# A change to a kernel

A Trainium2 kernel in Tile. Each change is traced through the code before it is run; then its result is given, and at the end why.

## The inputs

From the reference program:

~~~python
kernel_name = 'mk_gnn_ffn_d4_gnn_r8_32a928'
~~~

The reference program's inputs, by name, type and shape:

~~~text
x: float32 [256, 768]
src: int32 [4096]
dst: int32 [4096]
edge_type_3: int32 [4096]
L0_gnn_query_embs: float32 [8, 64, 768]
L0_gnn_W_rel1: float32 [3, 768, 768]
L0_gnn_W_root1: float32 [768, 768]
L0_gnn_b1: float32 [768]
L0_gnn_W_rel2: float32 [3, 768, 768]
L0_gnn_W_root2: float32 [768, 768]
L0_gnn_b2: float32 [768]
L0_gnn_Wg: float32 [768, 1536]
L0_gnn_bg: float32 [768]
L0_gnn_Wq: float32 [768, 1536]
L0_gnn_bq: float32 [768]
L0_ffn_g1: float32 [768]
L0_ffn_b1: float32 [768]
L0_ffn_g2: float32 [768]
L0_ffn_b2: float32 [768]
L0_ffn_Wr: float32 [768]
L0_ffn_br: float32 []
L0_ffn_Wq: float32 [768, 768]
L0_ffn_bq: float32 [768]
L0_ffn_Wk: float32 [768, 768]
L0_ffn_bk: float32 [768]
L0_ffn_Wv: float32 [768, 768]
L0_ffn_bv: float32 [768]
L0_ffn_Wo: float32 [768, 768]
L0_ffn_bo: float32 [768]
L0_ffn_Wm: float32 [768, 768]
L0_ffn_bm: float32 [768]
L0_ffn_W1: float32 [768, 384]
L0_ffn_bf1: float32 [384]
L0_ffn_W2: float32 [384, 768]
L0_ffn_bf2: float32 [768]
L1_gnn_W1: float32 [768, 1024]
L1_gnn_a_src1: float32 [4, 256]
L1_gnn_a_dst1: float32 [4, 256]
L1_gnn_b1: float32 [1024]
L1_gnn_g1: float32 [1024]
L1_gnn_be1: float32 [1024]
L1_gnn_Wr1: float32 [768, 1024]
L1_gnn_br1: float32 [1024]
L1_gnn_W2: float32 [1024, 768]
L1_gnn_a_src2: float32 [1, 768]
L1_gnn_a_dst2: float32 [1, 768]
L1_gnn_b2: float32 [768]
L1_gnn_g2: float32 [768]
L1_gnn_be2: float32 [768]
L1_gnn_Wr2: float32 [1024, 768]
L1_gnn_br2: float32 [768]
L1_ffn_Wr: float32 [8, 768]
L1_ffn_Wi: float32 [8, 384, 768]
L1_ffn_bi: float32 [8, 384]
L1_ffn_Wo: float32 [8, 768, 384]
L1_ffn_bo: float32 [8, 768]
L2_gnn_W1: float32 [1024, 768]
L2_gnn_att_src1: float32 [8, 128]
L2_gnn_att_dst1: float32 [8, 128]
L2_gnn_b1: float32 [1024]
L2_gnn_W2: float32 [768, 1024]
L2_gnn_att_src2: float32 [1, 768]
L2_gnn_att_dst2: float32 [1, 768]
L2_gnn_b2: float32 [768]
L2_ffn_gate_w: float32 [8, 768]
L2_ffn_gate_b: float32 [8]
L2_ffn_W1: float32 [8, 768, 768]
L2_ffn_B1: float32 [8, 768]
L2_ffn_W3: float32 [8, 768, 768]
L2_ffn_B3: float32 [8, 768]
L2_ffn_W2: float32 [8, 384, 768]
L2_ffn_B2: float32 [8, 768]
L2_ffn_Ws1: float32 [768, 768]
L2_ffn_Bs1: float32 [768]
L2_ffn_Ws3: float32 [768, 768]
L2_ffn_Bs3: float32 [768]
L2_ffn_Ws2: float32 [384, 768]
L2_ffn_Bs2: float32 [768]
L3_gnn_W: float32 [64, 64]
L3_gnn_attn_l: float32 [1, 12, 64]
L3_gnn_attn_r: float32 [1, 12, 64]
L3_gnn_W_res: float32 [64, 64]
L3_ffn_W_qkv: float32 [2304, 768]
L3_ffn_b_qkv: float32 [2304]
L3_ffn_W_gate: float32 [8, 768]
L3_ffn_b_gate: float32 [8]
L3_ffn_A: float32 [8, 16, 768]
L3_ffn_B_lora: float32 [8, 2304, 16]
L3_ffn_W_proj: float32 [768, 768]
L3_ffn_b_proj: float32 [768]
~~~

## The kernel

This version passes the check below. Parts that the changes do not touch are left out, as marked.

~~~python
from contextlib import ExitStack
import concourse.bass as bass
import concourse.tile as tile
from concourse import mybir
from concourse._compat import with_exitstack
from concourse.masks import make_identity
F32 = mybir.dt.float32
BF16 = mybir.dt.bfloat16
F16 = mybir.dt.float16
I32 = mybir.dt.int32
AF = mybir.ActivationFunctionType
OP = mybir.AluOpType
# ... lines 13 to 15 left out
P = 128
N = 256
# ... lines 18 to 22 left out
NB, LQ = 8, 64
RING, PIECE = 8, 3 * D
NPB = N // NB
EPS = 1e-5
BIG = 1e30
# ... lines 28 to 35 left out
COL_AT = {}
# ... lines 37 to 41 left out
SMALL_AT = {}
# ... lines 43 to 47 left out
def graph_ffn_stack_kernel(ctx: ExitStack, tc: tile.TileContext, a: dict, out: bass.AP):
    nc = tc.nc
    const = ctx.enter_context(tc.tile_pool(name="const", bufs=1))
    small = ctx.enter_context(tc.tile_pool(name="small", bufs=2))
    wpool = ctx.enter_context(tc.tile_pool(name="weights", bufs=RING))
    psum = ctx.enter_context(tc.tile_pool(name="psum", bufs=1, space=bass.MemoryType.PSUM))
    psacc = ctx.enter_context(tc.tile_pool(name="psacc", bufs=2, space=bass.MemoryType.PSUM))
    turn, side = [0], [0]
    def one_bank(tag, name):
        return psum.tile([P, 512], F32, tag=tag, name=name, bufs=2 if tag == "al" else 1)
    def bank(name="ps"):
        turn[0] += 1
        return one_bank(("al", "sd", "al", "qy")[turn[0] % 4], name)
    def side_bank(name):
        side[0] += 1
        return one_bank("sd" if side[0] % 3 == 1 else "al", name)
    def acc2(name="acc"):
        return psacc.tile([P, 2, 512], F32, tag="acc", name=name)
    def st(shape, name, dtype=F32, bufs=2):
        return small.tile(shape, dtype, tag=name, name=name, bufs=bufs)
# ... lines 68 to 77 left out
    def mm_t(ps, w, lo, xT, kcs, start=True, stop=True, fixed=False):
# ... lines 79 to 93 left out
    for i, n in enumerate(("src", "dst", "edge_type_3")):
# ... lines 95 to 99 left out
    def col(name, i):
        at = COL_AT[name] + i
        return cols[:, at:at + 1]
    qcols = const.tile([P, 2, KD], F32, name="qcols")
    for i, n in enumerate(("L0_ffn_bq", "L3_ffn_b_qkv")):
        nc.vector.tensor_scalar(qcols[:, i, :], cols[:, COL_AT[n]:COL_AT[n] + KD], QSCALE, None, op0=OP.mult)
    ident = const.tile([P, P], F32, name="ident")
    make_identity(nc, ident)
# ... lines 108 to 110 left out
    pin = tc.keep_in_program_order
    def moments(src, d, c, fixed=False, begin=None):
# ... lines 113 to 116 left out
        for j in range(2):
            if begin is not None:
# ... lines 119 to 130 left out
    def norm_fixed(src, dst, d, c, spread, g=None, b=None, then=None):
# ... lines 132 to 134 left out
        for j in range(2):
            hs = slice(j * w, (j + 1) * w)
            if g is None:
# ... lines 138 to 142 left out
            if then is not None:
                then(j)
    def norm(src, dst, d, c, g=None, b=None, spread=None):
        mv, rs = spread or spread_of(src, d, c)
        nc.vector.reciprocal(rs, rs)
        if g is None:
# ... lines 149 to 155 left out
    def turn_blocks(src, dst, c, ks, step=3, func=AF.Copy):
        for k in ks:
            ps = bank("ps_tr")[:, :step * P].rearrange("p (k n) -> p k n", k=step)
            for j in range(step):
                nc.tensor.transpose(ps[:, j, :], src[:, c, (k + j) * P:(k + j + 1) * P], ident)
            nc.scalar.activation(dst[:, k:k + step, c * P:(c + 1) * P], ps, func)
    def rank_mask(v, n, k, name):
        gt = st([P, NC, n, n], f"gt{n}")
        eq = st([P, NC, n, n], f"eq{n}")
        other = v[:, :, None, :].to_broadcast([P, NC, n, n])
        own = v[:, :, :, None].to_broadcast([P, NC, n, n])
        nc.vector.tensor_tensor(gt, other, own, OP.is_gt)
        nc.vector.tensor_tensor(eq, other, own, OP.is_equal)
        nc.vector.tensor_tensor(eq, eq, tri[:, None, :n, :n].to_broadcast([P, NC, n, n]), OP.mult)
# ... lines 170 to 175 left out
    def softmax8(v):
        m = st([P, NC], "sm_m")
        nc.vector.tensor_reduce(m, v, AX.X, OP.max)
        nc.vector.tensor_tensor(v, v, m[:, :, None].to_broadcast([P, NC, 8]), OP.subtract)
        nc.scalar.activation(v, v, AF.Exp)
    def normalize8(v):
# ... lines 182 to 184 left out
        nc.vector.tensor_tensor(v, v, s[:, :, None].to_broadcast([P, NC, 8]), OP.mult)
# ... lines 186 to 188 left out
        ps = bank("ps_router")
# ... lines 190 to 196 left out
    def attention(pool, qT, kT, v, ctxT):
        def weigh(hp):
            acc = acc2("lg_acc")
            lg = acc.rearrange("p j (c n) -> p j c n", c=NC)
            for c in range(NC):
                for j in range(2):
                    r = slice(j * 64, (j + 1) * 64)
                    nc.tensor.matmul(lg[:, j, c, :], qT[r, hp, c * P:(c + 1) * P], kT[r, hp, :], start=True, stop=True)
# ... lines 205 to 217 left out
        def mix(hp, pr):
            pt = pool.tile([P, 2, NC, N], F32, tag="at_pt", name="at_pt", bufs=2)
            for j in range(2):
                ps = bank("ps_pt").rearrange("p (k n) -> p k n", k=NC)
                for k in range(NC):
                    for c in range(NC):
                        nc.tensor.transpose(ps[:, k, c * P:(c + 1) * P], pr[:, j, c, k * P:(k + 1) * P], ident)
                (nc.vector.tensor_copy if j == 0 else nc.scalar.copy)(pt[:, j, :, :], ps)
# ... lines 226 to 231 left out
            nc.scalar.copy(ctxT[:, hp, :], ps)
        ahead = [weigh(0), weigh(1)]
        for hp in range(KD):
            mix(hp, ahead.pop(0))
            if hp + 2 < KD:
                ahead.append(weigh(hp + 2))
    def dots(pool, a2, xl, c, H, C, ws, heads):
        for h in heads:
            for w, r in enumerate(ws):
# ... lines 241 to 243 left out
    def gat(pool, xl, H, C, a2, cnt, neg, clamp, post, by_pair, ready=None, spread=None, fill=None, depth=6):
        heads = range(0, H, 2)
        units = [(h, d) for h in heads for d in range(NC)] if by_pair else [(h, d) for d in range(NC) for h in heads]
# ... lines 247 to 249 left out
        def source(h, d):
            if h in spreads:
                return
            if ready is not None:
                ready(h)
            spreads[h] = ps = one_bank("al", "ps_row").rearrange("p (k n) -> p k n", k=2)
            if spread is not None:
                spread(h, w, ps)
                return
            for j in range(w):
                for c in range(NC):
                    pin(nc.tensor.matmul(ps[:, j, c * P:(c + 1) * P], a2[:, 0, c, h + j:h + j + 1].to_broadcast([P, P]), ident,
# ... lines 262 to 269 left out
        def least(h, d):
            z = zs[h, d]
            m = st([P, 2], "gat_m", bufs=5)
            for j in range(w):
                pin(nc.vector.tensor_tensor_reduce(z[:, j, :], z[:, j, :], neg[:, d, :], -1.0, 3e38, OP.add, OP.min,
# ... lines 275 to 279 left out
        def counted(h, d):
# ... lines 281 to 283 left out
            for j in range(w):
                pin(nc.vector.tensor_tensor_reduce(z[:, j, :], z[:, j, :], cnt[:, d, :], 1.0, 0.0, OP.mult, OP.add,
                                                   accum_out=rs[d][:, h + j:h + j + 1]))
        def turn(h, d):
            tps[h, d] = ps = one_bank("sd" if units.index((h, d)) % 2 else "qy", "ps_pt").rearrange(
                "p (h s n) -> p h s n", h=2, s=NC)
            for j in range(w):
                for s in range(NC):
                    pin(nc.tensor.transpose(ps[:, j, s, :], zs[h, d][:, j, s * P:(s + 1) * P], ident))
        def keep(h, d):
            pts[h, d] = pt = pool.tile([P, 2, NC, P], F32, tag="gat_pt", name="gat_pt", bufs=3)
            pin(nc.scalar.copy(pt[:, :w], tps[h, d][:, :w]))
        def mix(h, d):
            if d not in accs:
                accs[d] = acc2("gat_acc")
            for lo in range(h * C, (h + w) * C, wide):
                i, at, j = lo // half, lo % half, lo // C - h
                for s in range(NC):
                    pin(nc.tensor.matmul(accs[d][:, i, at:at + wide], pts[h, d][:, j, s, :], xl[:, s, lo:lo + wide],
                                         start=s == 0, stop=s == NC - 1))
            if by_pair and (h + w) % (H // 2) == 0:
                due.append((d, range(h + w - H // 2, h + w)))
            elif not by_pair and h + w == H:
                due.append((d, range(H)))
# ... lines 308 to 312 left out
        ms, n = {}, len(units)
        for t in range(-3, n + 3):
            now, due = due, []
            if t + 3 < n:
                source(*units[t + 3])
            if 0 <= t + 2 < n:
                summed(*units[t + 2])
            if 0 <= t < n:
                ms[t] = least(*units[t])
                exps(*units[t], ms[t])
            if 0 <= t + 1 < n:
                leaky(*units[t + 1])
            if 0 <= t - 2 < n:
                keep(*units[t - 2])
            if 0 <= t - 1 < n:
                counted(*units[t - 1])
                turn(*units[t - 1])
            for args in now:
                settle(*args)
            if fill is not None:
                fill()
            if 0 <= t - 2 < n:
                mix(*units[t - 2])
        for args in due:
            settle(*args)
    def scaled(dst, acc, r, C, H, hs, d, plus):
# ... lines 339 to 342 left out
        for h in hs:
            i, at, s = h * C // half, h * C % half, slice(h * C, (h + 1) * C)
            pin(nc.vector.scalar_tensor_tensor(dst[:, d, s], acc[:, i, at:at + C], r[:, h:h + 1], plus[:, s],
                                               op0=OP.mult, op1=OP.add))
    def products(w, xT, kcs, m, put):
        h = m // 2
        for c in range(NC):
            acc = acc2("side_acc")
# ... lines 351 to 356 left out
    held = ctx.enter_context(tc.tile_pool(name="keep", bufs=1, space=bass.MemoryType.DRAM))
    def bias_store(pool, name, n, w):
        at, m = COL_AT[name], w * 8 * n
        ps = bank("ps_b")
        nc.tensor.transpose(ps[:m, :P], cols[:, at:at + m], ident)
# ... lines 362 to 386 left out
    with tc.tile_pool(name="g0", bufs=1) as g0, tc.tile_pool(name="g0t", bufs=2) as g0t, \
            tc.tile_pool(name="g0s", bufs=3) as g0s, tc.tile_pool(name="g0w", bufs=5) as g0w:
# ... lines 389 to 399 left out
        def z_of(w, hT, z, c, i, fixed=False):
            ps = acc2("ps_z")[:, 0, :384] if fixed else bank("ps_z")[:, :384]
# ... lines 402 to 406 left out
            nc.scalar.copy(z[:, c, i * 384:(i + 1) * 384], ps)
        ws = [load_w(a["L0_gnn_W_rel1"][r], "w_rel") for r in range(NREL)]
        w_root = load_w(a["L0_gnn_W_root1"], "w_root")
        qT = g0.tile([P, KD, NB * LQ], F32, name="qT")
        nc.sync.dma_start(qT, a["L0_gnn_qT"].rearrange("(c p) n -> p c n", p=P))
# ... lines 412 to 417 left out
        with tc.tile_pool(name="graph", bufs=1) as gp, tc.tile_pool(name="onehot", bufs=5) as oh:
# ... lines 419 to 430 left out
            accs = [acc2(f"cnt_acc{s}") for s in range(NC)]
            last = NE // P - 1
            for e in range(NE // P):
                src1 = oh.tile([P, N], BF16, name="src1")
                nc.vector.tensor_scalar(src1, iota_h[:, :N], idf[:, 0, e:e + 1], None, op0=OP.is_equal)
                key1 = oh.tile([P, NREL * N], BF16, name="key1")
                nc.vector.tensor_scalar(key1, iota_h, key[:, e:e + 1], None, op0=OP.is_equal)
# ... lines 438 to 448 left out
            deg = acc2("deg")
# ... lines 450 to 465 left out
            for d in range(NC):
                for s in range(NC):
                    nc.tensor.transpose(ps[:, d, s * P:(s + 1) * P], allT[:, s, d * P:(d + 1) * P], ident)
# ... lines 469 to 475 left out
        sela = gt.tile([P, 8, LQ], BF16, name="sela")
        selb = gt.tile([P, 2, 8, LQ], BF16, name="selb")
        nc.vector.tensor_copy(sela[0:64], ident[0:64, None, 0:64].to_broadcast([64, 8, LQ]))
        nc.vector.tensor_copy(sela[64:P], ident[64:P, None, 64:P].to_broadcast([64, 8, LQ]))
        id16 = ident[64:P, 64:P].rearrange("p (t n) -> p t n", t=4)
# ... lines 481 to 483 left out
        for i in range(2):
            nc.vector.tensor_copy(selb[0:64, i], ident[0:64, None, 0:64].to_broadcast([64, 8, LQ]))
            nc.vector.tensor_copy(selb[64:P, i], nodes[64:P, i * 8:(i + 1) * 8, None].to_broadcast([64, 8, LQ]))
        steps, pending = [0], []
        def later(n, *fns):
            pending.append((steps[0] + n, fns))
# ... lines 490 to 495 left out
        def split3(ps, name, then):
            t = g0s.tile([P, 576], F32, tag="stg", name=name)
            parts = t.bitcast(BF16).rearrange("p (s d) -> p s d", s=3)
            later(0, lambda: pin(nc.scalar.copy(parts[:, 0, :], ps)))
            later(1, lambda: pin(nc.vector.tensor_tensor(ps, ps, parts[:, 0, :], OP.subtract)))
            later(6, lambda: pin(nc.scalar.copy(parts[:, 1, :], ps)))
            later(7, lambda: pin(nc.vector.tensor_tensor(parts[:, 2, :], ps, parts[:, 1, :], OP.subtract)))
            later(7, lambda: then(parts))
        def q_terms(w, c, i):
            fs = slice(i * 384, (i + 1) * 384)
            ps = side_bank("ps_qg")[:, :384]
            for k in range(KD):
                pin(nc.tensor.matmul(ps, qT[:, k, c * P:(c + 1) * P], w(k, i * 384, (i + 1) * 384),
# ... lines 509 to 544 left out
        def alpha_nodes(w, hT, c):
            al_ps[c] = [one_bank("al", "ps_alpha")[:, :384] for _ in range(2)]
            for i in range(2):
                for k in range(KD):
                    pin(nc.tensor.matmul(al_ps[c][i], hT[:, k, c * P:(c + 1) * P], w(k, i * 384, (i + 1) * 384),
                                         start=k == 0, stop=False))
                    yield
        blended = set()
        def z_beside(w, hT, c, i, put):
            ps = one_bank("sd", "ps_z")[:, :384]
            for k in range(KD):
                while (c, k // 2) not in blended:
                    yield
                pin(nc.tensor.matmul(ps, hT[:, k, c * P:(c + 1) * P], w(k, i * 384, (i + 1) * 384),
                                     start=k == 0, stop=k == KD - 1))
                if k == KD - 1:
                    later(1, lambda: put(i, ps))
                yield
        def put_here(z):
            return lambda i, ps: pin(nc.scalar.copy(z[:, i * 3:(i + 1) * 3, :], ps.rearrange("p (o n) -> p o n", o=3)))
        def put_away(stored):
            def put(i, ps):
                t = g0s.tile([P, 576], F32, tag="stg", name="z_half")[:, :384]
                pin(nc.scalar.copy(t, ps))
                nc.sync.dma_start(stored[i], t)
            return put
        summed = {}
        def pause(n):
            for _ in range(n):
                yield
        def alpha_gates(w, qiT, c, first=0, last=KD):
            for f in range(first, last):
                while not all((b, f) in summed and steps[0] >= summed[b, f] + 5 for b in range(c * 4, c * 4 + 4)):
                    yield
                for i in range(2):
                    pin(nc.tensor.matmul(al_ps[c][i], qiT[:, f, c * P:(c + 1) * P], w(f, i * 384, (i + 1) * 384),
                                         start=False, stop=f == KD - 1))
                    yield
        def blend(hT, qiT, nT, qy, c):
            cs = slice(c * P, (c + 1) * P)
            als = []
            def take():
                for i in range(2):
                    als.append(g0s.tile([P, 576], F32, tag="stg", name="al")[:, :384])
# ... lines 589 to 598 stand in the diff
                    tag = "sd" if c == 0 or t == 0 else "al"
                    sg.append(one_bank(tag, "ps_blend")[:, :256].rearrange("p (k n) -> p k n", k=2))
                    for k in range(2):
                        o = t * 2 + k
                        pin(nc.tensor.transpose(sg[0][:, k, :], als[o // 3][:, (o % 3) * P:(o % 3 + 1) * P], ident))
                    pin(nc.scalar.activation(th, qiT[:, ks, cs], AF.Tanh))
                def weigh(t=t, th=th, old=old, new=new, sg=sg):
                    pin(nc.vector.tensor_tensor(new, th, old, OP.subtract))
                    for k in range(2):
                        pin(nc.scalar.activation(sg[0][:, k, :], sg[0][:, k, :], AF.Sigmoid,
                                                 bias=col("L0_gnn_bq", t * 2 + k)))
                def mix(th=th, old=old, new=new, sg=sg, t=t):
                    pin(nc.vector.tensor_tensor(th, sg[0], new, OP.mult))
                    pin(nc.vector.tensor_tensor(new, th, old, OP.add))
                    blended.add((c, t))
                later(first + gap * t, turn_up)
                later(first + gap * t + (c == 0), weigh)
                later(first + gap * t + 2 * (c == 0), mix)
            return iter(())
        def residual(hT, c):
            acc = acc2("ps_h")
            for o in range(KD):
                pin(nc.tensor.transpose(acc[:, o // 3, o % 3 * P:(o % 3 + 1) * P], hT[:, o, c * P:(c + 1) * P], ident))
            def take(j):
                xs = x[:, c, j * 384:(j + 1) * 384]
                pin(nc.vector.tensor_tensor(xs, acc[:, j, :384], xs, OP.add))
            return take
        def run(*gens):
            for g in gens:
                for _ in g:
                    steps[0] += 100
                    flush()
                steps[0] += 100
                flush()
        def chained(*makers):
            for make in makers:
                yield from make()
        z0 = None
        for layer in range(2):
            summed.clear()
            blended.clear()
            bias = ("L0_gnn_b1", "L0_gnn_b2")[layer]
            if layer == 0:
                run(q_terms(w_gb, 0, 0), q_terms(w_gb, 0, 1))
            gT = feature_tile("gT")
            for o in range(KD):
                ps = bank("ps_rgcn")[:, :N]
                mm_t(ps, w_root, o * P, hT, KD, stop=False)
                for r in range(NREL):
                    for s in range(NC):
                        z = zs[r][:, s, o * P:(o + 1) * P] if z0 is None or r or s else z0[:, o, :]
# ... lines 650 to 652 left out
            wa = load_w(a["L0_gnn_WqAT"], "w_qa")
            wb = load_w(a["L0_gnn_WqBT"], "w_qb")
            qiT = g0.tile([P, KD, N], F32, tag="qiT", name="qiT")
            nT = feature_tile("nT")
            qy = one_bank("qy", "ps_qy")
            if layer == 0:
                ws = [load_w(a["L0_gnn_W_rel2"][r], "w_rel") for r in range(NREL)]
                z0, z1 = qiT[:, :, :P], dram.tile([2, P, 384], F32, tag="z1", name="z1", bufs=1)
                run(q_terms(w_gb, 1, 0))
                side[0] = 0
                beside = chained(lambda: q_terms(w_gb, 1, 1), lambda: node_terms(w_ga, gT, 1, 0),
                                 lambda: q_terms(w_gb, 2, 0), lambda: q_terms(w_gb, 3, 0),
                                 lambda: node_terms(w_ga, gT, 1, 1), lambda: q_terms(w_gb, 2, 1),
                                 lambda: q_terms(w_gb, 3, 1), lambda: pause(2), lambda: alpha_nodes(wa, gT, 0),
                                 lambda: alpha_gates(wb, qiT, 0), lambda: blend(gT, qiT, nT, qy, 0),
                                 lambda: pause(2), lambda: alpha_nodes(wa, gT, 1),
                                 lambda: z_beside(ws[0], nT, 0, 0, put_here(z0)), lambda: alpha_gates(wb, qiT, 1, 0, 1),
                                 lambda: z_beside(ws[0], nT, 0, 1, put_here(z0)), lambda: alpha_gates(wb, qiT, 1, 1, 2),
                                 lambda: z_beside(ws[1], nT, 0, 0, put_away(z1)), lambda: alpha_gates(wb, qiT, 1, 2, 3),
                                 lambda: z_beside(ws[1], nT, 0, 1, put_away(z1)), lambda: alpha_gates(wb, qiT, 1, 3))
            else:
                run(node_terms(w_ga, gT, 1, 0))
                side[0] = 0
                beside = chained(lambda: node_terms(w_ga, gT, 1, 1), lambda: pause(10), lambda: alpha_nodes(wa, gT, 0),
                                 lambda: alpha_gates(wb, qiT, 0), lambda: blend(gT, qiT, nT, qy, 0),
                                 lambda: pause(3), lambda: alpha_nodes(wa, gT, 1), lambda: alpha_gates(wb, qiT, 1))
            def form(b, f):
                fs = slice(f * P, (f + 1) * P)
                g = wtile("gate", (NPB, LQ))
                for u in range(2):
                    acc = acc2("gate_acc")
                    for i in range(2):
                        pin(nc.tensor.matmul(acc[:, i, :], ga[:, b, fs], sela, start=True, stop=False))
                        pin(nc.tensor.matmul(acc[:, i, :], gb[0:112, u, b, fs], selb[0:112, i], start=False, stop=True))
                    steps[0] += 1
                    next(beside, None)
                    if layer == 0 and u and n >= half * KD - 2:
                        next(beside, None)
                    flush()
                    pin(nc.scalar.activation(g[:, u * 16:(u + 1) * 16, :].rearrange("p n l -> p (n l)"),
                                             acc.rearrange("p a n -> p (a n)"), AF.Sigmoid, bias=bg[:, f:f + 1]))
                return g
# ... lines 695 to 723 stand in the diff
            if layer == 0:
                zs = [wtile("z", (NC, D)) for _ in range(NREL)]
                more = [(2, 0, 1)] + [(r, 1, i) for r in range(NREL) for i in range(2)]
                z_of(ws[2], hT, zs[2], 0, 0, True)
            for _ in beside:
                steps[0] += 1
                flush()
            if layer == 0:
                for i in range(2):
                    nc.sync.dma_start(zs[1][:, 0, i * 384:(i + 1) * 384], z1[i])
                w_root = load_w(a["L0_gnn_W_root2"], "w_root")
                w_ga = load_w(a["L0_gnn_WgAT"], "w_ga")
            while pending:
                steps[0] += 1
                flush()
            blend(gT, qiT, nT, qy, 1)
            while pending or more:
                steps[0] += 1
                flush()
                if more and not pending:
                    r, c, i = more.pop(0)
                    z_of(ws[r], hT, zs[r], c, i, True)
        ends = residual(hT, 1)
        gate_ctx.close()
    rel_ctx.close()
    rows = ctx.enter_context(tc.tile_pool(name="rows", bufs=5))
    masks = ctx.enter_context(tc.tile_pool(name="masks", bufs=1))
    cnt = masks.tile([P, NC, N], F32, name="cnt")
    nc.sync.dma_start(cnt, kept)
    neg = masks.tile([P, NC, N], F32, name="neg")
    cnt1 = masks.tile([P, NC, N], F32, name="cnt1")
    neg1 = masks.tile([P, NC, N], F32, name="neg1")
    def wide(name):
        return masks.tile([P, 2048], F32, tag="wide", name=name)
    def normed():
        return wide("xn")[:, :NC * D].rearrange("p (c d) -> p c d", c=NC)
    def row(name):
        src = a[name]
        t = rows.tile([P, 1024], F32, tag="row", name="row")[:, :src.shape[0]]
        nc.gpsimd.dma_start(t, src.partition_broadcast(P))
        return t
    with tc.tile_pool(name="f0", bufs=4) as f0, tc.tile_pool(name="f0t", bufs=5) as f0t, \
            tc.tile_pool(name="f0a", bufs=3) as f0a:
# ... lines 767 to 782 left out
        before = f0a.tile([P, NC, N], F32, name="before", bufs=1)
        for c in range(NC):
            bi = f0a.tile([P, N], I32, name="before_i", bufs=1)
            nc.gpsimd.iota(bi, pattern=[[1, N]], base=-c * P, channel_multiplier=-1)
            nc.vector.tensor_scalar(before[:, c, :], bi, 0.0, None, op0=OP.is_lt)
        ps = bank("ps_score")[:, :N]
        for k in range(KD):
            nc.tensor.matmul(ps, col("L0_ffn_Wr", k).to_broadcast([P, P]), nT[:, k, :], start=k == 0, stop=k == KD - 1)
        sc = f0a.tile([P, N], F32, name="sc", bufs=1)
        at = SMALL_AT["L0_ffn_br"]
        nc.scalar.activation(sc, ps, AF.Sigmoid, bias=smalls[:, at:at + 1])
# ... lines 794 to 796 left out
        wcol = f0a.tile([P, NC], F32, name="wcol", bufs=1)
        for c in range(NC):
            t1 = f0a.tile([P, N], F32, name="t1", bufs=2)
            t2 = f0a.tile([P, N], F32, name="t2", bufs=2)
            nc.vector.tensor_tensor(t1[:, :P], sc[:, c * P:(c + 1) * P], ident, OP.mult)
            nc.vector.tensor_reduce(own[:, c:c + 1], t1[:, :P], AX.X, OP.add)
            nc.vector.tensor_scalar(t1, sc, own[:, c:c + 1], None, op0=OP.is_lt)
            nc.vector.scalar_tensor_tensor(t2, sc, own[:, c:c + 1], before[:, c, :], op0=OP.is_equal, op1=OP.mult)
            nc.vector.tensor_tensor(t1, t1, t2, OP.add)
            nc.vector.tensor_reduce(mask[:, c:c + 1], t1, AX.X, OP.add)
        top = float(max(1, int(round(0.15 * N))))
        nc.vector.tensor_scalar(keep, mask, top, None, op0=OP.is_ge)
        nc.vector.tensor_scalar(mask, mask, top, None, op0=OP.is_lt)
        tot = st([P, 1], "sc_tot")
        nc.vector.tensor_reduce(tot, sc, AX.X, OP.add)
        nc.vector.tensor_scalar(tot, tot, 1e-6, None, op0=OP.add)
        nc.vector.reciprocal(tot, tot)
        nc.vector.tensor_scalar(wcol, own, tot, None, op0=OP.mult)
        ps = bank("ps_pool")
        for f in range(KD):
            for c in range(NC):
                nc.tensor.matmul(ps[:, f:f + 1], nrm[:, c, f * P:(f + 1) * P], wcol[:, c:c + 1],
                                 start=c == 0, stop=c == NC - 1)
        pooled = f0a.tile([P, KD], F32, name="pooled", bufs=1)
        nc.vector.tensor_copy(pooled, ps[:, :KD])
        aT, kT = tr("aT"), tr("kT")
        for dst, wn in ((aT, "L0_ffn_Wq"), (kT, "L0_ffn_Wk")):
            w = load_w(a[wn], "w_qk")
            for o in range(KD):
                ps = bank("ps_qk")[:, :N]
                mm_t(ps, w, o * P, nT, KD)
                if dst is aT:
                    nc.scalar.activation(dst[:, o, :], ps, AF.Identity, bias=qcols[:, 0, o:o + 1], scale=QSCALE)
                else:
                    nc.scalar.activation(dst[:, o, :], ps, AF.Identity, bias=col("L0_ffn_bk", o))
        v = nat("v")
        w = load_w(a["L0_ffn_Wv"], "w_v")
        bv = row("L0_ffn_bv")
        for c in range(NC):
            acc = acc2("v_acc")
            mm_n(acc, w, nT, KD, c, D)
# ... lines 838 to 848 stand in the diff
        hh, ao = nat("hh"), nat("ao")
        w = load_w(a["L0_ffn_Wo"], "w_o")
        bo, bm = row("L0_ffn_bo"), row("L0_ffn_bm")
        for c in range(NC):
            acc = acc2("o_acc")
            mm_n(acc, w, cT, KD, c, D)
            nc.vector.tensor_tensor(halves(ao[:, c, :]), acc[:, :, :384], halves(bo), OP.add)
            nc.vector.tensor_scalar(ao[:, c, :], ao[:, c, :], mask[:, c:c + 1], None, op0=OP.mult)
            nc.vector.tensor_tensor(ao[:, c, :], ao[:, c, :], hs[:, c, :], OP.add)
            nc.vector.scalar_tensor_tensor(ao[:, c, :], bm, keep[:, c:c + 1], ao[:, c, :], op0=OP.mult, op1=OP.add)
        w = load_w(a["L0_ffn_Wm"], "w_m")
        n2, n2T = nat("n2"), tr("n2T")
        g_row, b_row = row("L0_ffn_g2"), row("L0_ffn_b2")
        accs = []
        for c in range(NC):
            accs.append(acc2("m_acc"))
            mm_n(accs[c], w, mT, KD, c, D)
        for c in range(NC):
            def add(j):
                js = slice(j * 384, (j + 1) * 384)
                pin(nc.vector.scalar_tensor_tensor(hh[:, c, js], accs[c][:, j, :384], keep[:, c:c + 1], ao[:, c, js],
                                                   op0=OP.mult, op1=OP.add))
            norm_fixed(hh, n2, D, c, root(moments(hh, D, c, True, add), True), g_row, b_row,
                       lambda j: turn_blocks(n2, n2T, c, [j * 3]))
        w = load_w(a["L0_ffn_W1"], "w_f1")
        fT = tr("fT")
        for o in range(3):
            ps = bank("ps_f1")[:, :N]
            mm_t(ps, w, o * P, n2T, KD)
            nc.scalar.activation(fT[:, o, :], ps, AF.Gelu, bias=col("L0_ffn_bf1", o))
        w = load_w(a["L0_ffn_W2"], "w_f2")
        bf2 = row("L0_ffn_bf2")
        for c in range(NC):
            nc.vector.tensor_tensor(hh[:, c, :], hh[:, c, :], bf2, OP.add)
            nc.vector.tensor_tensor(x[:, c, :], x[:, c, :], hh[:, c, :], OP.add)
        xn = normed()
        for c in range(NC):
            acc = acc2("f2_acc")
            mm_n(acc, w, fT, 3, c, D)
            nc.vector.tensor_tensor(halves(x[:, c, :]), acc[:, :, :384], halves(x[:, c, :]), OP.add)
            norm(x, xn, D, c)
    def plan(tiles):
        base, room, jump, more = [0] * 8, [0] * 8, [0] * 8, []
        for u, parts in enumerate(tiles):
            at = u * P
            for r, first, n in parts:
                if first == 0:
                    base[r] = at
                assert base[r] + first == at
                room[r] += n
                at += n
        for r in range(8):
            if room[r] < min(N, 2 * N // (r + 1)):
                jump[r] = (len(tiles) + len(more)) * P - room[r] - base[r]
                more.append(r)
        return base, room, jump, more
    def ranked(pool, mask):
        def tmp(shape, name, dtype=F32):
            return pool.tile(shape, dtype, name=name)
        ps = bank("ps_pos")
# ... lines 909 to 916 left out
        total = known[:, 16:24]
        gt, eq = tmp([P, 8, 8], "rank_gt"), tmp([P, 8, 8], "rank_eq")
        other = total[:, None, :].to_broadcast([P, 8, 8])
        own = total[:, :, None].to_broadcast([P, 8, 8])
        nc.vector.tensor_tensor(gt, other, own, OP.is_gt)
        nc.vector.tensor_tensor(eq, other, own, OP.is_equal)
# ... lines 923 to 927 left out
        nc.vector.scalar_tensor_tensor(is_r, rank[:, None, :].to_broadcast([P, 8, 8]), float(P),
                                       by_128[:, :, None].to_broadcast([P, 8, 8]), op0=OP.mult, op1=OP.is_equal)
        nc.vector.tensor_tensor(gt, is_r, by_128[:, None, :].to_broadcast([P, 8, 8]), OP.mult)
# ... lines 931 to 933 left out
        return known[:, :16].rearrange("p (c e) -> p c e", c=NC), total, is_r, who
    def dispatch(pool, plan_t, mask, before, total, is_r):
# ... lines 936 to 938 left out
        for i in range(3):
            nc.vector.tensor_tensor(q[:, i], is_r.rearrange("p r e -> p e r"),
                                    plan_t[:, i, None, :].to_broadcast([P, 8, 8]), OP.mult)
        of = tmp([P, 3, 8], "of_expert")
        nc.vector.tensor_reduce(of, q, AX.X, OP.add)
        full = tmp([P, 8], "over_e")
        nc.vector.tensor_tensor(full, total, of[:, 1], OP.is_gt)
# ... lines 946 to 949 left out
        base, room, jump = (of[:, i, None, :].to_broadcast([P, NC, 8]) for i in range(3))
        v = tmp([P, NC, 8], "row_v")
        nc.vector.tensor_tensor(v, before, room, OP.is_ge)
        nc.vector.tensor_tensor(v, v, jump, OP.mult)
        nc.vector.tensor_tensor(v, v, base, OP.add)
        nc.vector.tensor_tensor(v, v, before, OP.add)
# ... lines 956 to 964 left out
        def rest(cw, first, n):
            weights = tmp([P, NC, 2], "row_w")
            for i, t in enumerate((lo, hi)):
                nc.vector.tensor_tensor(t, t, ends[:, :, i, None].to_broadcast([P, NC, 8]), OP.is_equal)
# ... lines 969 to 972 left out
            mix = neg1.rearrange("p c (j n) -> p c j n", j=2)
            mixT = [cnt1[:, u, :] for u in range(n)]
            for u in range(n):
                for c in range(NC):
                    for j in range(2):
                        nc.vector.tensor_scalar(mix[:, c, j, :], count_up[:, u * P:(u + 1) * P], rel[:, c, j:j + 1],
                                                weights[:, c, j:j + 1], op0=OP.is_equal, op1=OP.mult)
                nc.vector.tensor_tensor(mix[:, :, 0, :], mix[:, :, 0, :], mix[:, :, 1, :], OP.add)
                ps = bank("ps_mix")[:, :N]
                for c in range(NC):
                    nc.tensor.transpose(ps[:, c * P:(c + 1) * P], mix[:, c, 0, :], ident)
                nc.scalar.copy(mixT[u], ps)
# ... lines 985 to 993 left out
        nc.vector.tensor_tensor(t, is_r[:72], sel[:, None, :].to_broadcast([72, 8, 8]), OP.mult)
# ... lines 995 to 997 left out
    def find(pool, places, first, n, name):
        hot = wide("hot").bitcast(BF16).rearrange("p (q m) -> p q m", q=4)[:, :, :n * P]
        for c in range(NC):
            for j in range(2):
                nc.vector.tensor_scalar(hot[:, c * 2 + j, :], count_up[:, :n * P], float(first), places[:, c, j:j + 1],
                                        op0=OP.add, op1=OP.is_equal)
        ps = bank("ps_slot")
# ... lines 1005 to 1008 left out
        slots = pool.tile([P, n], I32, name=name)
# ... lines 1010 to 1020 left out
    def tile_t(pool, xg, name):
        t = pool.tile([P, KD, P], F32, name=name)
        for k in range(0, KD, 3):
            ps = bank("ps_xg")[:, :384].rearrange("p (k n) -> p k n", k=3)
            for j in range(3):
                pin(nc.tensor.transpose(ps[:, j, :], xg[:, (k + j) * P:(k + j + 1) * P], ident))
            nc.scalar.copy(t[:, k:k + 3, :], ps)
        return t
    def first_rows(pool, places, name):
        at = pool.tile([P, NC, P], F32, name="first_at")
        for c in range(NC):
            nc.vector.tensor_scalar(at[:, c, :], count_up[:, :P], places[:, c, 0:1], None, op0=OP.is_equal)
            nc.vector.scalar_tensor_tensor(at[:, c, :], count_up[:, :P], places[:, c, 1:2], at[:, c, :],
                                           op0=OP.is_equal, op1=OP.add)
        t = pool.tile([P, KD, P], F32, name=name)
        for k in range(0, KD, 3):
            ps = bank("ps_xg")[:, :384].rearrange("p (k n) -> p k n", k=3)
            for j in range(3):
                for c in range(NC):
                    pin(nc.tensor.matmul(ps[:, j, :], xn[:, c, (k + j) * P:(k + j + 1) * P], at[:, c, :],
                                         start=c == 0, stop=c == NC - 1))
            nc.scalar.copy(t[:, k:k + 3, :], ps)
        return t
    def by_parts(ps, parts, xT, k, ws, lo, hi, start, stop):
        at = 0
        for r, _, n in parts:
            pin(nc.tensor.matmul(ps[at:at + n, :], xT[:, k, at:at + n], ws[r](k, lo, hi), start=start, stop=stop))
            at += n
    def down_tile(gT, ws, parts, y):
        for i in range(2):
# ... lines 1051 to 1053 left out
            nc.scalar.copy(y[:, i * 384:(i + 1) * 384], ps)
    def add_rows(gathered, ys, rows, weights, last=None):
        table = ys.rearrange("u p d -> (u p) d")
        for c in range(NC):
            for j in range(2):
                y = gathered("yg") if last is None or c * j == 0 else last
# ... lines 1060 to 1079 left out
    def pick(pool, is_e, parts):
        t = pool.tile([72, P], BF16, name="own")
        at = 0
        for r, _, n in parts:
            nc.vector.tensor_copy(t[:, at:at + n], is_e[:, r:r + 1].to_broadcast([72, n]))
            at += n
        return t
    def turned(pool, g):
        gT = pool.tile([P, 3, P], F32, name="g_turned")
        ps = bank("ps_g")[:, :384].rearrange("p (k n) -> p k n", k=3)
        for k in range(3):
            pin(nc.tensor.transpose(ps[:, k, :], g[:, k * P:(k + 1) * P], ident))
        nc.scalar.copy(gT, ps)
        return gT
    def finish(pool, to, gT, ws, parts):
        y = pool.tile([P, D], F32, tag="y", name="y")
        down_tile(gT, ws, parts, y)
        if to is not None:
# ... lines 1098 to 1101 left out
    def stream(pieces, held_by_others):
        loaded, freed, rings, at = {}, set(), {"w": [None] * (RING - len(held_by_others)) + held_by_others}, [0]
        freed.add(None)
        def pump(upto=None):
            while at[0] < len(pieces if upto is None else pieces[:upto]):
                key, ring, bufs, load = pieces[at[0]]
# ... lines 1108 to 1111 left out
                keys.append(key)
                at[0] += 1
# ... lines 1114 to 1122 left out
    results = [held.tile([len(t) + len(plan(t)[3]), P, D], F32, name=f"ys{i}") for i, t in enumerate((TILES1, TILES2))]
# ... lines 1124 to 1128 left out
    def constants(pool):
        zero = pool.tile([P, D], F32, name="zero")
        nc.gpsimd.memset(zero, 0.0)
        for i, tiles in enumerate((TILES1, TILES2)):
            more = results[i][len(tiles) - MIXED[i]:]
            nc.gpsimd.dma_start(more.rearrange("u p d -> p u d"), zero[:, None, :].to_broadcast([P, more.shape[0], D]))
            for j, values in enumerate(plan(tiles)[:3]):
                for r, value in enumerate(values):
# ... lines 1137 to 1139 left out
        for g in range(3):
            r = slice(g * 32, g * 32 + 8)
            nc.vector.tensor_copy(sel[r], ident[r, g * 32:g * 32 + 8])
# ... lines 1143 to 1155 left out
    with tc.tile_pool(name="g1", bufs=1) as g1, tc.tile_pool(name="g1a", bufs=2) as g1a:
# ... lines 1157 to 1169 left out
        for c in range(NC):
            acc = acc2("xl_acc")
            mm_n(acc, w, h0T, KD, c, hc)
            for i in range(2):
                nc.scalar.copy(xl[:, c, i * 512:(i + 1) * 512], acc[:, i, :])
# ... lines 1175 to 1179 left out
        def put(c, acc):
            nc.scalar.copy(halves(r1[:, c, :]), acc)
# ... lines 1182 to 1189 left out
        gat(g1a, xl, 4, 256, a2, cnt1, neg1, OP.add, post, False, fill=fill, depth=5,
# ... lines 1191 to 1202 left out
        for c in range(NC):
            turn_chunk(h1, h1T, 8, c)
            acc = acc2("xl2_acc")
            mm_n(acc, w, h1T, 8, c, D)
            nc.scalar.copy(halves(xl2[:, c, :]), acc[:, :, :384])
# ... lines 1208 to 1227 left out
        gat(g1a, xl2, 1, D, a2, cnt1, neg1, OP.add, post, False, fill=fill, depth=5,
# ... lines 1229 to 1236 left out
    def weights_t(pool, cw, n, name):
        cwT = pool.tile([n, N], F32, name=name)
        nc.vector.memset(cwT, 1.0)
        ps = bank("ps_cw")
        for c in range(NC):
            nc.tensor.transpose(ps[:8, c * P:(c + 1) * P], cw[:, c, :], ident)
        nc.vector.tensor_copy(cwT[:8, :], ps[:8, :N])
        return cwT
    with tc.tile_pool(name="f1", bufs=1) as f1, tc.tile_pool(name="f1a", bufs=2) as f1a:
# ... lines 1246 to 1254 left out
        before, total, is_r, who = ranked(f1, mask)
# ... lines 1256 to 1263 left out
        places, is_e, over, rest = dispatch(f1, plans[0], mask, before, total, is_r)
# ... lines 1265 to 1274 left out
        def up(xgT, parts, own):
            ps = acc2("up_acc")[:, 0, :384]
# ... lines 1277 to 1284 left out
        for u, parts in enumerate(TILES1):
# ... lines 1286 to 1293 left out
        with tc.If(count > 0, preferred_fallthrough_block=False):
            slots = find(f1, places, len(TILES1) * P, len(more), "slots1_more")
            for j, r in enumerate(more):
# ... lines 1297 to 1310 left out
        for u, parts in enumerate(TILES1):
# ... lines 1312 to 1320 left out
            if last is not None:
# ... lines 1322 to 1324 left out
            if last is not None:
# ... lines 1326 to 1330 left out
        for c in range(NC):
            accs.append(acc2("moe_acc"))
# ... lines 1333 to 1338 left out
    with tc.tile_pool(name="g2", bufs=1) as g2, tc.tile_pool(name="g2a", bufs=2) as g2a:
# ... lines 1340 to 1348 left out
        for c in range(NC):
            acc = acc2("xl3_acc")
            mm_n(acc, w, xT, KD, c, hc)
            for i in range(2):
                nc.scalar.copy(xl[:, c, i * 512:(i + 1) * 512], acc[:, i, :])
# ... lines 1354 to 1358 left out
        gat(g2a, xl, 8, 128, a2, cnt, neg, OP.add, post, True,
# ... lines 1360 to 1370 left out
        for c in range(NC):
            acc = acc2("xl4_acc")
            mm_n(acc, w, h1T, 8, c, D)
            nc.scalar.copy(halves(xl2[:, c, :]), acc[:, :, :384])
# ... lines 1375 to 1380 left out
        gat(g2a, xl2, 1, D, a2, cnt, neg, OP.add, post, False,
            ready=lambda h: dots(g2a, a2, xl2, 1, 1, D, (asrc, adst), (0,)))
    heads3 = ctx.enter_context(tc.tile_pool(name="late", bufs=1)).tile([P, KD, P + 4], F32, name="heads3")
    def diagonal(t, name):
        for j in range(2):
            js = slice(j * 64, (j + 1) * 64)
            if len(t.shape) == 3:
                nc.gpsimd.dma_start(t[js, :, js], a[name][:, None, :].to_broadcast([64, t.shape[1], 64]))
            else:
                nc.gpsimd.dma_start(t[js, js], a[name])
    def rows_of_heads():
        for i, n in enumerate(("L3_gnn_attn_l", "L3_gnn_attn_r")):
# ... lines 1393 to 1398 left out
    with tc.tile_pool(name="f2", bufs=1) as f2, tc.tile_pool(name="f2a", bufs=2) as f2a:
# ... lines 1400 to 1408 left out
        def up(o, w1, w3, xT, n, b1, b3, gT, between):
            p1, p3 = (bank(f"ps_e{i}")[:, :2 * n].rearrange("p (k n) -> p k n", k=2) for i in range(2))
            for ps, w in ((p1, w1), (p3, w3)):
                for j in range(2):
                    mm_t(ps[:, j, :], w, j * 384 + o * P, xT, KD, fixed=True)
                if ps is p1 and between is not None:
# ... lines 1415 to 1433 left out
        at = SMALL_AT["L2_ffn_gate_b"]
        s8 = st([P, NC, 8], "s8")
        nc.vector.tensor_tensor(s8, cw, smalls[:, None, at:at + 8].to_broadcast([P, NC, 8]), OP.add)
# ... lines 1437 to 1440 left out
        nc.vector.tensor_scalar(gneg, gm, 1.0, BIG, op0=OP.subtract, op1=OP.mult)
        s4 = s8.rearrange("p c (g j) -> p (c g) j", g=4)
        for t, op in ((gm, OP.mult), (gneg, OP.add)):
            nc.vector.tensor_tensor(s4, s4, t.rearrange("p c g -> p (c g)")[:, :, None].to_broadcast([P, NC * 4, 2]), op)
# ... lines 1445 to 1452 left out
        def load(r, kind, ring=None):
# ... lines 1454 to 1462 left out
            if ring is not None:
# ... lines 1464 to 1466 left out
        for parts in TILES2:
            for kind in ("10", "11", "30", "31", "2"):
                for r, first, _ in parts:
                    if first == 0:
                        pieces.append(((r, kind), *(("d", DOWN) if kind == "2" else ("w", RING)),
                                       lambda r=r, kind=kind: load(r, kind)))
        pieces.append((("s", "2"), "w", RING, lambda: load("s", "2")))
# ... lines 1474 to 1483 left out
        for u, parts in enumerate(TILES2):
# ... lines 1485 to 1492 left out
        def up_tile(acc, xgT, parts, n, own, ks, u=None):
# ... lines 1494 to 1497 left out
            for k in ks:
                for i in range(2):
                    by_parts(acc[:, i, :384], parts, xgT, k, ws, i * 384, (i + 1) * 384, False, k == KD - 1)
                if k % 3 == 2 and u is not None:
# ... lines 1502 to 1511 left out
        def first_factor(acc):
            h = f2a.tile([P, 2, 384], F32, tag="h2", name="h2")
            nc.scalar.copy(h, acc[:, :, :384])
            return h
        count = nc.values_load(over[0:1, 0:1], min_val=0, max_val=1, **UNCHECKED)
        with tc.If(count > 0, preferred_fallthrough_block=False):
            slots = find(f2, places, len(TILES2) * P, len(more), "slots2_more")
            for j, r in enumerate(more):
# ... lines 1520 to 1523 left out
                for n in range(2):
                    acc = acc2("more_acc")
# ... lines 1526 to 1545 left out
        res3 = cnt1[:, 1, :P]
        for u, parts in enumerate(TILES2):
# ... lines 1548 to 1556 left out
            acc = acc2("up1_acc")
            up_tile(acc, now, parts, 0, own, range(6), u)
            h = first_factor(acc)
            if last is not None:
# ... lines 1561 to 1563 left out
            acc = acc2("up3_acc")
            up_tile(acc, now, parts, 1, own, range(3), u)
            if last is not None:
# ... lines 1567 to 1573 left out
        for c in range(NC):
            accs.append(acc2("moe2_acc"))
# ... lines 1576 to 1579 left out
    with tc.tile_pool(name="g3", bufs=1) as g3, tc.tile_pool(name="g3a", bufs=2) as g3a:
# ... lines 1581 to 1586 left out
        def heads_of(c):
            acc = acc2("ft_acc")
# ... lines 1589 to 1595 left out
            pin(nc.scalar.copy(ft[:, c, :].rearrange("p (i k f) -> p i k f", i=2, k=3), v[:, :, :, :P]))
        def residual_of(c):
            acc = acc2("res_acc")
# ... lines 1599 to 1601 left out
            pin(nc.scalar.copy(halves(res[:, c, :]), acc[:, :, :384]))
        heads_of(0)
        pieces = [(heads_of, 1), (residual_of, 0), (residual_of, 1)]
        def spread(h, w, ps):
            for j in range(w):
                pin(nc.tensor.matmul(ps[:, j, :], heads3[:, h // 2, P + j:P + j + 1].to_broadcast([P, P]), xT[:, h // 2, :],
# ... lines 1608 to 1620 left out
        gat(g3a, ft, 12, 64, a2, cnt, neg, OP.max, post, True, spread=spread)
        xn = last_xn
    with tc.tile_pool(name="f3", bufs=1) as f3, tc.tile_pool(name="f3a", bufs=3) as f3a:
# ... lines 1624 to 1630 left out
        at = SMALL_AT["L3_ffn_b_gate"]
        nc.vector.tensor_tensor(cw, cw, smalls[:, None, at:at + 8].to_broadcast([P, NC, 8]), OP.add)
# ... lines 1633 to 1638 left out
        ps = bank("ps_ad").rearrange("p (c n) -> p c n", c=4)
# ... lines 1640 to 1642 left out
        for c in range(NC):
            nc.vector.tensor_tensor(ad[:, c, :].rearrange("p (e r) -> p e r", e=8),
                                    ps[:, c, :].rearrange("p (e r) -> p e r", e=8),
                                    cw[:, c, :, None].to_broadcast([P, 8, 16]), OP.mult)
        adT = f3.tile([P, N], F32, name="adT")
        ps = bank("ps_adT")[:, :N]
        for c in range(NC):
            nc.tensor.transpose(ps[:, c * P:(c + 1) * P], ad[:, c, :], ident)
        nc.scalar.copy(adT, ps)
        aT = f3.tile([P, KD, N], F32, name="aT6")
        kT = f3.tile([P, KD, N], F32, name="kT6")
        for i, dst in enumerate((aT, kT)):
# ... lines 1655 to 1667 left out
        for c in range(NC):
            acc = acc2("v3_acc")
# ... lines 1670 to 1680 left out
        for c in range(NC):
            nc.vector.tensor_tensor(x[:, c, :], x[:, c, :], bp, OP.add)
            acc = acc2("p_acc")
# ... lines 1684 to 1686 left out
def _laid_out(inputs):
# ... lines 1688 to 1702 left out
    a["L0_gnn_qT"] = i["L0_gnn_query_embs"].reshape(NB * LQ, D).T
# ... lines 1704 to 1743 left out
~~~

## The check

Each version is built for the chip and then run in the instruction-level simulator with its race detector on. The run must end, and the outputs must be finite and agree with the reference within bounds. A version can fail by a data race, a semaphore race, a deadlock, NaN or inf, wrong values, a read of memory that it has not written, or a refusal by the build. The simulator fills memory that was never written with NaN and refuses most reads of bytes that still belong to an earlier tile. Tile gives a tile its slot at its first write; tiles of one tag take their slots in the order in which the code first writes them, while other ready work may be reordered; a deadlock over slots is found when the kernel is built. The race detector takes semaphore waits and drains, with what follows from them, as order. Queue order serves between TensorE's matmuls and transposes, except in the row-tile case below; on another engine it does not order a compute instruction's write after an earlier compute instruction's read, whatever the distance. It also counts as data races, when nothing orders them, two engines on one PSUM bank and 32-partition quadrant, reads included; two matmuls from different row tiles of one tiling mode into one bank and quadrant; and two Pool instructions in which different Q7 cores both read or both write the same 16 partitions, the cores being counted from each operand's start partition. A wait on an engine's compute instruction covers its earlier compute instructions. Most reads of SBUF or PSUM bytes last written under another tensor's name are refused, padding included.

## Change 1, to the kernel above

~~~diff
--- before.py
+++ after.py
@@ -589,10 +589,11 @@
                     pin(nc.scalar.copy(als[i], al_ps[c][i]))
             first, gap = ((2, 3) if layer == 0 else (3, 9)) if c == 0 else (2, 0)
             later(1, take)
+            ths = g0s.tile([P, 576], F32, tag="stg", name="th") if c == 0 else None
             for t in range(3):
                 ks = slice(t * 2, t * 2 + 2)
                 at = 256 if c == 0 or t != 1 else 0
-                th = qy[:, at:at + 256].rearrange("p (k n) -> p k n", k=2)
+                th = (qy[:, at:at + 256] if ths is None else ths[:, :256]).rearrange("p (k n) -> p k n", k=2)
                 old, new = hT[:, ks, cs], nT[:, ks, cs]
                 sg = []
                 def turn_up(t=t, th=th, ks=ks, sg=sg):
@@ -695,29 +696,51 @@
             def total(b, f, g):
                 pin(nc.vector.tensor_reduce(qiT[:, f, b * NPB:(b + 1) * NPB], g, AX.X, OP.add))
                 summed[b, f] = steps[0]
+            def product(b, f, g):
+                q = qT[:, f, b * LQ:(b + 1) * LQ]
+                pin(nc.gpsimd.tensor_tensor(g, g, q[:, None, :].to_broadcast([P, NPB, LQ]), OP.mult))
+            asides = [0]
+            def put_aside(b, f):
+                q_ps = qy[:, asides[0] % 4 * LQ:(asides[0] % 4 + 1) * LQ]
+                asides[0] += 1
+                pin(nc.scalar.copy(q_ps, qT[:, f, b * LQ:(b + 1) * LQ]))
+                return q_ps
+            def whole(b, f, g, q_ps):
+                pin(nc.vector.tensor_tensor(g, g, q_ps[:, None, :].to_broadcast([P, NPB, LQ]), OP.mult))
+                total(b, f, g)
+            def folded(b, f, g, after=5):
+                ps = []
+                def add(j):
+                    if j == 0:
+                        ps.append(acc2("ps_fold")[:, 0, :256] if after == 2 else one_bank("sd", "ps_fold")[:, :256])
+                    for i in range(2):
+                        k = j * 2 + i
+                        pin(nc.tensor.matmul(ps[0], ident, g[:, :, k * 8:(k + 1) * 8], start=k == 0, stop=k == 7))
+                for j in range(4):
+                    later(after + j, lambda j=j: add(j))
+                later(after + 5, lambda: total(b, f, ps[0].rearrange("p (n l) -> p n l", n=NPB)))
             half = NB // 2
             units = [(b, f) for b in range(half) for f in range(KD)]
             units += [(b, f) for f in range(KD) for b in range(half, NB)]
             waiting, before = [], None
-            for n, (b, f) in enumerate(units):
-                q = qT[:, f, b * LQ:(b + 1) * LQ]
-                if n % 3 == 2:
-                    at = (n // 3) % 4 * LQ
-                    q_ps = qy[:, at:at + LQ]
-                    pin(nc.scalar.copy(q_ps, q))
-                g = form(b, f)
+            for n, u in enumerate(units):
+                q_ps = put_aside(*u) if n % 3 == 2 else None
+                g = form(*u)
                 if n % 3 != 2:
-                    pin(nc.gpsimd.tensor_tensor(g, g, q[:, None, :].to_broadcast([P, NPB, LQ]), OP.mult))
-                    waiting.append((b, f, g))
+                    product(*u, g)
+                    if layer == 1 and n % 3 == 1 and n in (4, 13, 19, 25, 31, 46):
+                        folded(*u, g, 2 if n == 46 else 5)
+                    else:
+                        waiting.append((*u, g))
                     continue
-                late, waiting = waiting, []
+                late, waiting = waiting + [None], []
                 if before is not None:
                     total(*before)
                 total(*late[0])
-                pin(nc.vector.tensor_tensor(g, g, q_ps[:, None, :].to_broadcast([P, NPB, LQ]), OP.mult))
-                total(b, f, g)
+                whole(*u, g, q_ps)
                 before = late[1]
-            total(*before)
+            if before is not None:
+                total(*before)
             hT, more = nT, []
             if layer == 1:
                 start = moments(x, D, 0, True, residual(hT, 0))
@@ -838,11 +861,11 @@
             nc.vector.tensor_tensor(halves(v[:, c, :]), acc[:, :, :384], halves(bv), OP.add)
         cT = tr("cT")
         attention(f0a, aT, kT, v, cT)
-        nc.vector.tensor_scalar(neg, cnt, 0.0, -BIG, op0=OP.is_equal, op1=OP.mult)
-        nc.vector.tensor_copy(cnt1, cnt)
+        pin(nc.vector.tensor_scalar(neg, cnt, 0.0, -BIG, op0=OP.is_equal, op1=OP.mult))
+        pin(nc.vector.tensor_copy(cnt1, cnt))
         for d in range(NC):
-            nc.vector.tensor_tensor(cnt1[:, d, d * P:(d + 1) * P], cnt[:, d, d * P:(d + 1) * P], ident, OP.add)
-        nc.vector.tensor_scalar(neg1, cnt1, 0.0, -BIG, op0=OP.is_equal, op1=OP.mult)
+            pin(nc.vector.tensor_tensor(cnt1[:, d, d * P:(d + 1) * P], cnt[:, d, d * P:(d + 1) * P], ident, OP.add))
+        pin(nc.vector.tensor_scalar(neg1, cnt1, 0.0, -BIG, op0=OP.is_equal, op1=OP.mult))
         mT = tr("mT")
         for f in range(KD):
             nc.vector.scalar_tensor_tensor(mT[:, f, :], sc, pooled[:, f:f + 1], nT[:, f, :], op0=OP.mult, op1=OP.add)
~~~

### Trace

1. The diff, in order.
   - `blend`: for `c == 0`, `th` moves from PSUM `qy[:, 256:512]` to a new SBUF tile `ths` of tag "stg" (pool `g0s`, 3 slots). For `c == 1` it stays in `qy`.
   - Gate loop: `product`, `put_aside` and `whole` wrap old statements.
   - New `folded`: eight matmuls by `ident` into a bank of "sd" (1 slot), or "acc" (2 slots) for n = 46, then `total` on that PSUM tile.
   - Loop bookkeeping: `late` and `before` may now carry None.
   - `f0`: the `neg`, `cnt1` and `neg1` instructions become pinned.

2. Who writes `ths`, and does "stg" have room? `take` at `later(1)` first writes the two `als` tiles. `turn_up` first writes `th` at `later(2)` in layer 0 and `later(3)` in layer 1. The slot comes at first write, so the order is als0, als1, ths: three tiles in three slots. The `put_away` tiles of layer 0 come behind `z_beside`, which waits until (0,0), (0,1) and (0,2) are in `blended`. By then the last `mix` has been issued, and nothing of the blend stands behind them. `split3` tiles belong to earlier terms with their last use at +7. The room suffices.

3. Operands of the new `th`: `[P,2,128]` fp32. Tanh writes it before `weigh` reads it. `weigh` subtracts two SBUF operands, both starting at partition 0. `mix` takes `sg[0]` from PSUM and `new` from SBUF, so one PSUM input. Reuse over t = 0, 1, 2 is ordered by tile dependencies. With gap 3, turn_up, weigh and mix fall at 2,3,4, then 5,6,7, then 8,9,10.

4. `qy` quarters: `asides[0] % 4 * 64` gives 0, 64, 128, 192, 0 and so on, equal to the old `(n // 3) % 4 * LQ`. For c = 1, `turn_up` writes the used part of `qy` before it is read. No unwritten byte is met.

5. Bookkeeping. At n = 2, `waiting` is [0, 1], `late` is [0, 1, None] and `before` is unit 1. At n = 5 in layer 1, unit 4 was folded: `late` is [3, None], unit 1 and unit 3 are totalled, and `before` is None. At n = 8 the guard skips. At n = 47, unit 43 is totalled as `before`, then 45, then 47; `before` is None and the last guard skips. Unit 46 is totalled by its fold. In layer 0, unit 46 is `before` and is totalled after the loop. All 48 pairs enter `summed` once.

6. Arithmetic of the fold: `g` is [P, 32, 64], and slice k gives [P, 32, 8], 256 moving columns. `ident` as stationary copies, and k = 0..7 accumulate with start only at k = 0 and stop at 7. The result at n*8+l is a partial sum over eight columns; the reduction over the last axis of `(n l)` gives [P, 32]. This is the same sum of 64. The 256 fp32 columns fit one bank. A 3-D moving operand into a 2-D output is also the form of `sela`. The Trainium skill page on PSUM says `first_mm` clears bits in its bank and quadrants; the bank is the fold's own, so matmuls of other groups between the adds do not disturb it.

7. Gate slots. Unit n runs at steps 2n+1 and 2n+2. Its fold matmuls fall at 2n+7 to 2n+10, the end of unit n+4. The old `total` of such a unit came after form(n+4). The gate tile is held no longer than before. For n = 46 the adds are at 96..99, with no later gate.

8. Can "sd" deadlock in layer 1? `side[0] = 0` makes the side bank of `node_terms(…,1,1)` "sd". Its body is left out; `split3` shows that its last reader comes at +7. With six matmul steps that is about step 13 or 14. Folds: n=4 at 15-18, total 20; n=13 at 33-36, total 38; n=19 at 45-48, total 50; n=25 at 57-60, total 62; n=31 at 69-72, total 74.

9. Where is the blend? `alpha_gates` for f = 1 needs unit 19: `summed` is 50, so it is ready at 55 (formerly 48, 53). The matmuls are f=1 at 55,56, f=2 at 57,58, f=3 at 59,60, f=4 (unit 22 summed at 54, ready 59) at 61,62, f=5 at 63,64. `blend` is called at step 65. The `sg` tiles live at 68-70, 77-79 and 86-88.

10. Does fold 31 collide with the first `sg`? It first writes "sd" at step 69, while `mix` reading `sg` is issued at 70. PE thus waits at the fold for the Vector `mix`. `mix` needs the Sigmoid of step 69, ahead of that step's gate activation on ScalarE, and its input transposes of 68 are ahead on PE. Vector work before `mix` comes from units up to 32, whose gate matmuls ended at step 66. Nothing that `mix` needs stands behind the stalled matmul, if `pin` orders each engine by itself. That is a stall, not a cycle. What `pin` does across engines is not printed. The reverse case, an `sg` first written inside a fold, does not occur: the total at 74 precedes 77.

11. The acc fold of n = 46: its first write is at 96, in form(47) with u = 1, after that step's gate matmuls. It takes the slot of step 95's acc, whose activation is already issued. `residual(hT, 0)` then takes the slot of step 96's acc, activated right after. Its transposes do not wait for the fold's bank. The adds at 97, 98, 99 and the total at 101 run in the `for _ in beside` loop. `alpha_gates` of f = 5 waits for unit (6,5), ready at 106; the loop advances steps and flushes, so it ends.

12. Pinned `neg`, `cnt1`, `neg1`: they write bufs=1 tiles, read `cnt` and `ident`, and need no slot freed by later pinned work. Values are unchanged. The four follow their own data order.

13. Engine legality: the folds run on TensorE from SBUF to PSUM, `total` on VectorE from PSUM to SBUF, and GpSimd still touches only `g` and `qT` in SBUF. Cross-engine use of each PSUM tile passes through tile dependencies, so no unordered bank access arises.

14. Weighing: the riskiest new access is fold 31's first write to the single "sd" slot at step 69, before the `mix` of step 70. It closes because `later(first + gap * t + 2 * (c == 0), mix)` runs on Vector and depends on nothing behind that matmul. A build deadlock there is the remaining risk. No other fault was found, and the forecast is that the version passes.

Verdict before the run: it passes the check (chance of passing: 80 in 100).

### Result

The version passed the check. It also gave the right result on a Trainium2 chip.

## Why change 1 passed

A near version deadlocked:

~~~text
DeadlockException: Deadlock detected!
Tile router_w_8003 (needed by I-8004, InstDMACopy from kernel.py::188) is waiting for a slot of tag 'router_w' (without tag= or offset=, a tile's tag is its name) of pool 'small' (bufs=2); all of that tag's slots are held by router_w_4409, router_w_5890.
Tile ps_blend_2801 (needed by I-2802, InstMatmult from kernel.py::604) is waiting for a slot of tag 'sd' of pool 'psum' (bufs=1); all of that tag's slots are held by ps_fold_2779.
[cut]
~~~

From that version to this one:

~~~diff
--- before.py
+++ after.py
@@ -729,5 +729,5 @@
                 if n % 3 != 2:
                     product(*u, g)
-                    if layer == 1 and n % 3 == 1 and (n // 3 % 5 in (1, 4) or n == 46):
+                    if layer == 1 and n % 3 == 1 and n in (4, 13, 19, 25, 31, 46):
                         folded(*u, g, 2 if n == 46 else 5)
                     else:
@@ -862,9 +862,9 @@
         cT = tr("cT")
         attention(f0a, aT, kT, v, cT)
-        nc.vector.tensor_scalar(neg, cnt, 0.0, -BIG, op0=OP.is_equal, op1=OP.mult)
-        nc.vector.tensor_copy(cnt1, cnt)
+        pin(nc.vector.tensor_scalar(neg, cnt, 0.0, -BIG, op0=OP.is_equal, op1=OP.mult))
+        pin(nc.vector.tensor_copy(cnt1, cnt))
         for d in range(NC):
-            nc.vector.tensor_tensor(cnt1[:, d, d * P:(d + 1) * P], cnt[:, d, d * P:(d + 1) * P], ident, OP.add)
-        nc.vector.tensor_scalar(neg1, cnt1, 0.0, -BIG, op0=OP.is_equal, op1=OP.mult)
+            pin(nc.vector.tensor_tensor(cnt1[:, d, d * P:(d + 1) * P], cnt[:, d, d * P:(d + 1) * P], ident, OP.add))
+        pin(nc.vector.tensor_scalar(neg1, cnt1, 0.0, -BIG, op0=OP.is_equal, op1=OP.mult))
         mT = tr("mT")
         for f in range(KD):
~~~

The easiest place to break is tag "sd", one slot, shared by `ps_fold` and layer 1's `ps_blend`. With steps counted from the gate loop's start, `blend` is called at 65, so its "sd" banks live at 68 to 70, 77 to 79 and 86 to 88. An "sd" fold of unit n issues its adds at 2n+7 to 2n+10 and its `total` at 2n+12.

The line `n in (4, 13, 19, 25, 31, 46)` gives "sd" folds at 57 to 60 (total 62) and 69 to 72 (total 74), and none open at 77 or 86. Fold 31's first write waits for the `mix` issued at 70, which needs only earlier TensorE work, so it is a stall. Unit 46 uses "acc".

The near version's `n // 3 % 5 in (1, 4)` picks 28, 34 and 43. Fold 34 adds at 75 to 78, totals at 80. The pinned transpose of step 77 waits for its bank while the fold's add of step 78 is pinned behind it. The message says `ps_blend_2801` waits for "sd", held by `ps_fold_2779`; that this is fold 34 is likely, from the code. The `router_w` wait is likely a consequence. The repair also pins the `neg`, `cnt1` and `neg1` instructions; the two runs do not separate that from the new list, but the `sd` cycle needs only the list. The rule, slot at first write plus program order, comes from the check and the code.

The trace in hindsight. Steps 8 to 10 decided it: the recounted fold times, the blend times 68 to 70, 77 to 79 and 86 to 88, and the test of the reverse case, "the total at 74 precedes 77". The near version broke in that reverse case. Step 8's end of the `node_terms` bank ("about step 13 or 14") and step 2's last use of the `split3` tiles rest on left-out bodies. Step 10 left open what `pin` does across engines. The pass settles that this schedule has no slot cycle, and the chip's right result is a separate run that agrees.

To carry over. When delayed, pinned TensorE groups share a one-slot PSUM tag with other pinned work, tabulate each tile's first write and last reader by step, and check that no other tile's first write falls between a group's first and last matmul.
